# DLRM tower with CIN layers: regrouped scratch DMAs for the gathered embedding rows, and a later schedule for layer 0 and the x0 transpose on the tensor engine

A Trainium2 kernel in raw Bass, reviewed for correctness before it was run.

## The reference

~~~python
import numpy as np
import jax
import jax.numpy as jnp
def _softmax(x, axis=-1):
    return jax.nn.softmax(x, axis=axis)
def _gelu(x):
    return jax.nn.gelu(x, approximate=True)
def _silu(x):
    return jax.nn.silu(x)
def _sigmoid(x):
    return jax.nn.sigmoid(x)
def _layernorm(x, axis=-1, eps=1e-05):
    m = jnp.mean(x, axis=axis, keepdims=True)
    v = jnp.var(x, axis=axis, keepdims=True)
    return (x - m) / jnp.sqrt(v + eps)
def _scatter_add(tgt, idx, src, axis=0):
    return tgt.at[idx].add(src)
def _segment_sum(src, seg, n):
    return jax.ops.segment_sum(src, seg, n)
kernel_name = 'mk_dlrm_tower_d1_rec_r8_4e80d6'
def setup_inputs(seed: int=0):
    np.random.seed(seed)
    _w = jnp.asarray
    def _rec_inputs():
        import jax
        import jax.numpy as jnp
        _tk = jax.random.key(seed)
        dense_ctx = jax.random.normal(jax.random.fold_in(_tk, 190), (512, 16), jnp.float32)
        ids = jnp.stack([jax.random.randint(jax.random.fold_in(_tk, 200 + f), (512,), 0, v, jnp.int32) for f, v in enumerate([1000, 125000, 125000, 1250, 12500, 12500, 12500, 1000, 12500, 1000, 1000, 12500, 125000, 1000, 12500, 1250, 125000, 1250, 1000, 1000, 12500, 1000, 1250, 1250, 125000, 1250, 1000, 12500, 1250, 1000, 12500, 1000, 1250, 12500, 125000, 125000, 1250, 1000, 1250])], axis=1)
        tbl_0 = 0.05 * jax.random.normal(jax.random.fold_in(_tk, 500 + 0), (1000, 16), jnp.float32)
        tbl_1 = 0.05 * jax.random.normal(jax.random.fold_in(_tk, 500 + 1), (125000, 16), jnp.float32)
        tbl_2 = 0.05 * jax.random.normal(jax.random.fold_in(_tk, 500 + 2), (125000, 16), jnp.float32)
        tbl_3 = 0.05 * jax.random.normal(jax.random.fold_in(_tk, 500 + 3), (1250, 16), jnp.float32)
        tbl_4 = 0.05 * jax.random.normal(jax.random.fold_in(_tk, 500 + 4), (12500, 16), jnp.float32)
        tbl_5 = 0.05 * jax.random.normal(jax.random.fold_in(_tk, 500 + 5), (12500, 16), jnp.float32)
        tbl_6 = 0.05 * jax.random.normal(jax.random.fold_in(_tk, 500 + 6), (12500, 16), jnp.float32)
        tbl_7 = 0.05 * jax.random.normal(jax.random.fold_in(_tk, 500 + 7), (1000, 16), jnp.float32)
        tbl_8 = 0.05 * jax.random.normal(jax.random.fold_in(_tk, 500 + 8), (12500, 16), jnp.float32)
        tbl_9 = 0.05 * jax.random.normal(jax.random.fold_in(_tk, 500 + 9), (1000, 16), jnp.float32)
        tbl_10 = 0.05 * jax.random.normal(jax.random.fold_in(_tk, 500 + 10), (1000, 16), jnp.float32)
        tbl_11 = 0.05 * jax.random.normal(jax.random.fold_in(_tk, 500 + 11), (12500, 16), jnp.float32)
        tbl_12 = 0.05 * jax.random.normal(jax.random.fold_in(_tk, 500 + 12), (125000, 16), jnp.float32)
        tbl_13 = 0.05 * jax.random.normal(jax.random.fold_in(_tk, 500 + 13), (1000, 16), jnp.float32)
        tbl_14 = 0.05 * jax.random.normal(jax.random.fold_in(_tk, 500 + 14), (12500, 16), jnp.float32)
        tbl_15 = 0.05 * jax.random.normal(jax.random.fold_in(_tk, 500 + 15), (1250, 16), jnp.float32)
        tbl_16 = 0.05 * jax.random.normal(jax.random.fold_in(_tk, 500 + 16), (125000, 16), jnp.float32)
        tbl_17 = 0.05 * jax.random.normal(jax.random.fold_in(_tk, 500 + 17), (1250, 16), jnp.float32)
        tbl_18 = 0.05 * jax.random.normal(jax.random.fold_in(_tk, 500 + 18), (1000, 16), jnp.float32)
        tbl_19 = 0.05 * jax.random.normal(jax.random.fold_in(_tk, 500 + 19), (1000, 16), jnp.float32)
        tbl_20 = 0.05 * jax.random.normal(jax.random.fold_in(_tk, 500 + 20), (12500, 16), jnp.float32)
        tbl_21 = 0.05 * jax.random.normal(jax.random.fold_in(_tk, 500 + 21), (1000, 16), jnp.float32)
        tbl_22 = 0.05 * jax.random.normal(jax.random.fold_in(_tk, 500 + 22), (1250, 16), jnp.float32)
        tbl_23 = 0.05 * jax.random.normal(jax.random.fold_in(_tk, 500 + 23), (1250, 16), jnp.float32)
        tbl_24 = 0.05 * jax.random.normal(jax.random.fold_in(_tk, 500 + 24), (125000, 16), jnp.float32)
        tbl_25 = 0.05 * jax.random.normal(jax.random.fold_in(_tk, 500 + 25), (1250, 16), jnp.float32)
        tbl_26 = 0.05 * jax.random.normal(jax.random.fold_in(_tk, 500 + 26), (1000, 16), jnp.float32)
        tbl_27 = 0.05 * jax.random.normal(jax.random.fold_in(_tk, 500 + 27), (12500, 16), jnp.float32)
        tbl_28 = 0.05 * jax.random.normal(jax.random.fold_in(_tk, 500 + 28), (1250, 16), jnp.float32)
        tbl_29 = 0.05 * jax.random.normal(jax.random.fold_in(_tk, 500 + 29), (1000, 16), jnp.float32)
        tbl_30 = 0.05 * jax.random.normal(jax.random.fold_in(_tk, 500 + 30), (12500, 16), jnp.float32)
        tbl_31 = 0.05 * jax.random.normal(jax.random.fold_in(_tk, 500 + 31), (1000, 16), jnp.float32)
        tbl_32 = 0.05 * jax.random.normal(jax.random.fold_in(_tk, 500 + 32), (1250, 16), jnp.float32)
        tbl_33 = 0.05 * jax.random.normal(jax.random.fold_in(_tk, 500 + 33), (12500, 16), jnp.float32)
        tbl_34 = 0.05 * jax.random.normal(jax.random.fold_in(_tk, 500 + 34), (125000, 16), jnp.float32)
        tbl_35 = 0.05 * jax.random.normal(jax.random.fold_in(_tk, 500 + 35), (125000, 16), jnp.float32)
        tbl_36 = 0.05 * jax.random.normal(jax.random.fold_in(_tk, 500 + 36), (1250, 16), jnp.float32)
        tbl_37 = 0.05 * jax.random.normal(jax.random.fold_in(_tk, 500 + 37), (1000, 16), jnp.float32)
        tbl_38 = 0.05 * jax.random.normal(jax.random.fold_in(_tk, 500 + 38), (1250, 16), jnp.float32)
        _rk = jax.random.fold_in(_tk, 7)
        W_top1 = 0.05 * jax.random.normal(jax.random.fold_in(_tk, 801), (400, 512), jnp.float32)
        W_top2 = 0.0441942 * jax.random.normal(jax.random.fold_in(_tk, 802), (512, 256), jnp.float32)
        W_top3 = 0.0625 * jax.random.normal(jax.random.fold_in(_tk, 803), (256, 1), jnp.float32)
        b_top1 = jnp.zeros((512,), jnp.float32)
        b_top2 = jnp.zeros((256,), jnp.float32)
        return (dense_ctx, ids, tbl_0, tbl_1, tbl_2, tbl_3, tbl_4, tbl_5, tbl_6, tbl_7, tbl_8, tbl_9, tbl_10, tbl_11, tbl_12, tbl_13, tbl_14, tbl_15, tbl_16, tbl_17, tbl_18, tbl_19, tbl_20, tbl_21, tbl_22, tbl_23, tbl_24, tbl_25, tbl_26, tbl_27, tbl_28, tbl_29, tbl_30, tbl_31, tbl_32, tbl_33, tbl_34, tbl_35, tbl_36, tbl_37, tbl_38, W_top1, b_top1, W_top2, b_top2, W_top3)
    dense_ctx, ids, tbl_0, tbl_1, tbl_2, tbl_3, tbl_4, tbl_5, tbl_6, tbl_7, tbl_8, tbl_9, tbl_10, tbl_11, tbl_12, tbl_13, tbl_14, tbl_15, tbl_16, tbl_17, tbl_18, tbl_19, tbl_20, tbl_21, tbl_22, tbl_23, tbl_24, tbl_25, tbl_26, tbl_27, tbl_28, tbl_29, tbl_30, tbl_31, tbl_32, tbl_33, tbl_34, tbl_35, tbl_36, tbl_37, tbl_38, W_top1, b_top1, W_top2, b_top2, W_top3 = _rec_inputs()
    def _L0_rec_setup():
        import jax, jax.numpy as jnp
        import numpy as np
        B, F0, D = (256, 39, 16)
        CROSS = [128, 128, 128]
        key = jax.random.key(seed)
        k0, k1, k2, k3 = jax.random.split(key, 4)
        inputs = jax.random.normal(k0, (B, F0, D), dtype=jnp.float32)
        f0 = jax.random.normal(k1, (F0 * F0, CROSS[0]), dtype=jnp.float32) * 0.05
        f1 = jax.random.normal(k2, (CROSS[0] * F0, CROSS[1]), dtype=jnp.float32) * 0.05
        f2 = jax.random.normal(k3, (CROSS[1] * F0, CROSS[2]), dtype=jnp.float32) * 0.05
        return {'inputs': inputs, 'f0': f0, 'f1': f1, 'f2': f2}
    _L0_rec_all = _L0_rec_setup()
    _L0_rec_in = {k: v for k, v in _L0_rec_all.items() if k in ('f0', 'f1', 'f2')}
    del _L0_rec_all
    return {'dense_ctx': dense_ctx, 'ids': ids, 'tbl_0': tbl_0, 'tbl_1': tbl_1, 'tbl_2': tbl_2, 'tbl_3': tbl_3, 'tbl_4': tbl_4, 'tbl_5': tbl_5, 'tbl_6': tbl_6, 'tbl_7': tbl_7, 'tbl_8': tbl_8, 'tbl_9': tbl_9, 'tbl_10': tbl_10, 'tbl_11': tbl_11, 'tbl_12': tbl_12, 'tbl_13': tbl_13, 'tbl_14': tbl_14, 'tbl_15': tbl_15, 'tbl_16': tbl_16, 'tbl_17': tbl_17, 'tbl_18': tbl_18, 'tbl_19': tbl_19, 'tbl_20': tbl_20, 'tbl_21': tbl_21, 'tbl_22': tbl_22, 'tbl_23': tbl_23, 'tbl_24': tbl_24, 'tbl_25': tbl_25, 'tbl_26': tbl_26, 'tbl_27': tbl_27, 'tbl_28': tbl_28, 'tbl_29': tbl_29, 'tbl_30': tbl_30, 'tbl_31': tbl_31, 'tbl_32': tbl_32, 'tbl_33': tbl_33, 'tbl_34': tbl_34, 'tbl_35': tbl_35, 'tbl_36': tbl_36, 'tbl_37': tbl_37, 'tbl_38': tbl_38, 'W_top1': W_top1, 'b_top1': b_top1, 'W_top2': W_top2, 'b_top2': b_top2, 'W_top3': W_top3, 'L0_rec_f0': _L0_rec_in['f0'], 'L0_rec_f1': _L0_rec_in['f1'], 'L0_rec_f2': _L0_rec_in['f2']}
def reference(dense_ctx, ids, tbl_0, tbl_1, tbl_2, tbl_3, tbl_4, tbl_5, tbl_6, tbl_7, tbl_8, tbl_9, tbl_10, tbl_11, tbl_12, tbl_13, tbl_14, tbl_15, tbl_16, tbl_17, tbl_18, tbl_19, tbl_20, tbl_21, tbl_22, tbl_23, tbl_24, tbl_25, tbl_26, tbl_27, tbl_28, tbl_29, tbl_30, tbl_31, tbl_32, tbl_33, tbl_34, tbl_35, tbl_36, tbl_37, tbl_38, W_top1, b_top1, W_top2, b_top2, W_top3, L0_rec_f0, L0_rec_f1, L0_rec_f2):
    import jax
    import jax.numpy as jnp
    def _L0_rec_ref(inputs, f0, f1, f2):
        import jax, jax.numpy as jnp
        import numpy as np
        B, F0, D = (256, 39, 16)
        CROSS = [128, 128, 128]
        filters = [f0, f1, f2]
        x0 = inputs
        xk = inputs
        outs = []
        for W in filters:
            b, f, d = x0.shape
            g = xk.shape[1]
            z = jnp.einsum('bfd,bgd->bfgd', x0, xk).reshape(b, f * g, d)
            cur = jnp.einsum('bpd,pm->bmd', z, W)
            outs.append(cur)
            xk = cur
        result = jnp.concatenate(outs, axis=1)
        return jnp.sum(result, axis=-1)
    e = jnp.stack([tbl_0[ids[:, 0]], tbl_1[ids[:, 1]], tbl_2[ids[:, 2]], tbl_3[ids[:, 3]], tbl_4[ids[:, 4]], tbl_5[ids[:, 5]], tbl_6[ids[:, 6]], tbl_7[ids[:, 7]], tbl_8[ids[:, 8]], tbl_9[ids[:, 9]], tbl_10[ids[:, 10]], tbl_11[ids[:, 11]], tbl_12[ids[:, 12]], tbl_13[ids[:, 13]], tbl_14[ids[:, 14]], tbl_15[ids[:, 15]], tbl_16[ids[:, 16]], tbl_17[ids[:, 17]], tbl_18[ids[:, 18]], tbl_19[ids[:, 19]], tbl_20[ids[:, 20]], tbl_21[ids[:, 21]], tbl_22[ids[:, 22]], tbl_23[ids[:, 23]], tbl_24[ids[:, 24]], tbl_25[ids[:, 25]], tbl_26[ids[:, 26]], tbl_27[ids[:, 27]], tbl_28[ids[:, 28]], tbl_29[ids[:, 29]], tbl_30[ids[:, 30]], tbl_31[ids[:, 31]], tbl_32[ids[:, 32]], tbl_33[ids[:, 33]], tbl_34[ids[:, 34]], tbl_35[ids[:, 35]], tbl_36[ids[:, 36]], tbl_37[ids[:, 37]], tbl_38[ids[:, 38]]], axis=1)
    z = _L0_rec_ref(e, L0_rec_f0, L0_rec_f1, L0_rec_f2)
    z = z.reshape(z.shape[0], -1)
    h = jnp.concatenate([z, dense_ctx], axis=1)
    h = jnp.maximum(h @ W_top1 + b_top1, 0.0)
    h = jnp.maximum(h @ W_top2 + b_top2, 0.0)
    y = h @ W_top3
    return y
_drawn_inputs = setup_inputs
def setup_inputs(seed=0):
    import zlib
    import numpy as np
    out = dict(_drawn_inputs(seed))
    spreads = {'b_top1': (0.0, 0.637), 'b_top2': (0.0, 0.274)}
    factors = {'tbl_0': 4.38,
     'tbl_1': 4.949,
     'tbl_2': 4.839,
     'tbl_3': 5.078,
     'tbl_4': 5.089,
     'tbl_5': 4.958,
     'tbl_6': 4.819,
     'tbl_7': 4.879,
     'tbl_8': 4.961,
     'tbl_9': 4.271,
     'tbl_10': 5.291,
     'tbl_11': 4.73,
     'tbl_12': 4.423,
     'tbl_13': 4.569,
     'tbl_14': 4.873,
     'tbl_15': 5.032,
     'tbl_16': 5.255,
     'tbl_17': 5.031,
     'tbl_18': 5.426,
     'tbl_19': 4.802,
     'tbl_20': 4.995,
     'tbl_21': 4.836,
     'tbl_22': 4.703,
     'tbl_23': 4.948,
     'tbl_24': 4.545,
     'tbl_25': 4.762,
     'tbl_26': 4.854,
     'tbl_27': 5.199,
     'tbl_28': 4.668,
     'tbl_29': 4.783,
     'tbl_30': 4.79,
     'tbl_31': 4.122,
     'tbl_32': 4.737,
     'tbl_33': 4.986,
     'tbl_34': 4.676,
     'tbl_35': 4.868,
     'tbl_36': 4.697,
     'tbl_37': 5.135,
     'tbl_38': 4.873,
     'L0_rec_f1': 5.002,
     'L0_rec_f2': 8.0}
    for name, (base, spread) in spreads.items():
        noise = np.random.default_rng([zlib.crc32(name.encode()), seed]).standard_normal(out[name].shape)
        drawn = base * np.exp(spread * noise) if base else spread * noise
        out[name] = jnp.asarray(drawn.astype(out[name].dtype))
    for name, factor in factors.items():
        out[name] = (out[name] * factor).astype(out[name].dtype)
    return out
~~~

## The kernel before

This version passed the check below.

~~~python
from contextlib import ExitStack
import concourse.bass as bass
from concourse import mybir
F32 = mybir.dt.float32
F32R = mybir.dt.float32r
I32 = mybir.dt.int32
ALU = mybir.AluOpType
ACT = mybir.ActivationFunctionType
AX = mybir.AxisListType
B, F, D = 512, 39, 16
M = 128
BB = 32
NBLK = B // BB
COLS = BB * D
TILES = 4
TB = BB // TILES
SHIFTS = (F + 1) // 2
SPT = 3
L0T = -(-SHIFTS // SPT)
ROWS = SPT * F
FPC = 4
CH = -(-F // FPC)
GF = 4
NG = -(-F // GF)
FX = F + 1
PATTERN = ["adaadadaad", "adaadadaad", "adaadadaad", "adaadadaad"]
DIRECT = 2
D_RING, A_RING, P_RING = 2, 3, 4
D_OFF = [sum(p.count("d") for p in PATTERN[:t]) for t in range(TILES + 1)]
A_OFF = [sum(p.count("a") for p in PATTERN[:t]) for t in range(TILES + 1)]
ND, NA = D_OFF[TILES], A_OFF[TILES]
assert ND % D_RING == 0 and NA % A_RING == 0
P_OFF = [A_OFF[t] - DIRECT * t for t in range(TILES + 1)]
NP = P_OFF[TILES]
assert NP % P_RING == 0
ADD_OFF = [P_OFF[t] - t for t in range(TILES + 1)]
NADD = ADD_OFF[TILES]
EARLY_Z0 = 2
Z0_AT = [(0, 1), (0, 2), (0, 3), (1, 1), (1, 2)]
L0_AT = {0: {5: [0], 7: [1], 9: [2]}, 1: {1: [3], 3: [4], 6: [5], 8: [6]}}
GATHERS_AT = [0, 4, 3, 3]
SCR_DMAS, LOAD_DMAS = 8, 6
W2_EARLY = 28
def adds_before_free(p):
    t = max(t for t in range(TILES) if P_OFF[t] <= p)
    return ADD_OFF[t] + max(p - P_OFF[t], 1)
def starts(b):
    return isinstance(b, int) and b == 0
def build(nc, tables, ids, base, w0a, w0b, w1, w2, wt1, bt1, wt2, bt2, wt3, dense, mask, ident, out):
    scratch = nc.dram_tensor("x0_rows", (F + SHIFTS - 1, BB, D), F32, kind="Internal").ap()
    scr_rows = scratch.rearrange("f b d -> f (b d)")
    H1T, H2T = wt1.shape[1] // 128, wt2.shape[1] // 128
    with ExitStack() as ctx:
        def sb(name, shape, dt=F32):
            return ctx.enter_context(nc.sbuf_tensor(name, shape, dt))
        def sem(name):
            return ctx.enter_context(nc.semaphore(name))
        w1h = sb("w1h", [128, F * M], F32R)
        w1l = sb("w1l", [128, F * M], F32R)
        w0s = sb("w0s", [128, L0T, M])
        w2late = sb("w2late", [128, (F - W2_EARLY) * M])
        wt1_sb = sb("wt1_sb", [128, 4, H1T * 128])
        wt2_sb = sb("wt2_sb", [128, H1T, H2T * 128])
        wt3_sb = sb("wt3_sb", [128, H2T])
        bt1_sb = sb("bt1_sb", [128, H1T])
        bt2_sb = sb("bt2_sb", [128, H2T])
        mask_sb = sb("mask_sb", [128, TB])
        ident_sb = sb("ident_sb", [128, ROWS])
        dense_sb = sb("dense_sb", [16, B])
        ids_sb = sb("ids_sb", [128, NBLK * CH], I32)
        base_sb = sb("base_sb", [128, CH], I32)
        idx = sb("idx", [128, CH], I32)
        emb = sb("emb", [128, CH, D])
        x0t = sb("x0t", [128, COLS])
        pairs = sb("pairs", [128, L0T, COLS])
        x1f = sb("x1f", [128, COLS])
        x1h = sb("x1h", [128, COLS], F32R)
        x1l = sb("x1l", [128, COLS], F32R)
        x0c = sb("x0c", [128, TILES, FX])
        prods = sb("prods", [128, P_RING, GF * M])
        parts = sb("parts", [128, 2, 2 + DIRECT, GF * M])
        cur1 = sb("cur1", [128, 2, M])
        x0d = sb("x0d", [128, 2, TB, FX])
        gram = sb("gram", [128, FX, B])
        s0 = sb("s0", [128, B])
        s2 = sb("s2", [128, B])
        y_sb = sb("y_sb", [1, B])
        graw = gram[:, :, :].rearrange("p f b -> p (f b)")
        w1raw = graw[:, 0:F * M]
        w0braw = graw[:, F * M:F * M + L0T * M].rearrange("p (t m) -> p t m", m=M)
        w2early = pairs[:, :, :].rearrange("p t n -> p (t n)")
        h1 = prods[:, 0:H1T, :]
        h2 = parts[:, 0, 0:H2T, :]
        psd = [ctx.enter_context(nc.psum_tensor(f"psd{i}", [128, 512], F32)) for i in range(D_RING)]
        psa = [ctx.enter_context(nc.psum_tensor(f"psa{i}", [128, 512], F32)) for i in range(A_RING)]
        ps0 = ctx.enter_context(nc.psum_tensor("ps0", [128, 512], F32))
        pst = ctx.enter_context(nc.psum_tensor("pst", [128, 512], F32))
        psg = ctx.enter_context(nc.psum_tensor("psg", [128, 512], F32))
        ids_in, w0_in, w1_in, const_in, mlp_in, w2a_in, w2b_in = (
            sem(n) for n in ("ids_in", "w0_in", "w1_in", "const_in", "mlp_in", "w2a_in", "w2b_in"))
        w0_summed = sem("w0_summed")
        w1h_ready = sem("w1h_ready")
        w1l_ready = sem("w1l_ready")
        ones_ready = sem("ones_ready")
        idx_ready = sem("idx_ready")
        gathered = sem("gathered")
        scr_written = sem("scr_written")
        loaded = sem("loaded")
        z0_ready = sem("z0_ready")
        l0_done = sem("l0_done")
        tr_done = sem("tr_done")
        x1f_ready = sem("x1f_ready")
        x1h_ready = sem("x1h_ready")
        x1l_ready = sem("x1l_ready")
        x0c_ready = sem("x0c_ready")
        y_d = sem("y_d")
        y_a = sem("y_a")
        acc_steps = sem("acc_steps")
        act_prods = sem("act_prods")
        pool_adds = sem("pool_adds")
        c1_ready = sem("c1_ready")
        x0d_ready = sem("x0d_ready")
        g2_done = sem("g2_done")
        g2_copied = sem("g2_copied")
        l2_done = sem("l2_done")
        s2_ready = sem("s2_ready")
        h1_done = sem("h1_done")
        h1_ready = sem("h1_ready")
        h2_done = sem("h2_done")
        h2_ready = sem("h2_ready")
        y_done = sem("y_done")
        y_ready = sem("y_ready")
        stored = sem("stored")
        block = ctx.enter_context(nc.Block())
        @block.sync
        def _(sp):
            def rows_to_dram(b):
                sp.wait_ge(gathered, 16 * CH * (b + 1))
                if not starts(b):
                    sp.wait_ge(loaded, 16 * LOAD_DMAS * b)
                for j in range(FPC):
                    n = len(range(j, F, FPC))
                    rows = scratch[j:F:FPC, :, :].rearrange("c b d -> b c d")
                    sp.dma_start(rows, emb[BB * j:BB * j + BB, 0:n, :]).then_inc(scr_written, 16)
                    n = len(range(j, SHIFTS - 1, FPC))
                    rows = scratch[F + j:F + SHIFTS - 1:FPC, :, :].rearrange("c b d -> b c d")
                    sp.dma_start(rows, emb[BB * j:BB * j + BB, 0:n, :]).then_inc(scr_written, 16)
            def load_rows(b):
                sp.wait_ge(scr_written, 16 * SCR_DMAS * (b + 1))
                if not starts(b):
                    sp.wait_ge(l0_done, b)
                    sp.wait_ge(tr_done, b)
                for k in range(SPT):
                    sp.dma_start(x0t[F * k:F * k + F, :], scr_rows[0:F, :]).then_inc(loaded, 16)
                for k in range(SPT):
                    n = len(range(k, SHIFTS, SPT))
                    src = bass.AP(scr_rows.tensor, k * COLS, [[COLS, F], [SPT * COLS, n], [1, COLS]])
                    sp.dma_start(pairs[F * k:F * k + F, 0:n, :], src).then_inc(loaded, 16)
            sp.dma_start(ids_sb[:, :], ids).then_inc(ids_in, 16)
            sp.dma_start(base_sb[:, :], base).then_inc(ids_in, 16)
            sp.dma_start(w0s[0:ROWS, :, :], w0a).then_inc(w0_in, 16)
            sp.dma_start(w0braw[F:ROWS, 0, :], w0b[F:ROWS, 0, :]).then_inc(w0_in, 16)
            sp.dma_start(w0braw[0:ROWS, 1:L0T, :], w0b[:, 1:L0T, :]).then_inc(w0_in, 16)
            sp.dma_start(w1raw.rearrange("g (f m) -> g f m", m=M), w1.rearrange("(f g) m -> g f m", g=128)).then_inc(w1_in, 16)
            rows_to_dram(0)
            load_rows(0)
            rows_to_dram(1)
            load_rows(1)
            rows_to_dram(2)
            load_rows(2)
            with sp.Fori(1, NBLK - 2) as b:
                rows_to_dram(b + 2)
                load_rows(b + 2)
            w2v = w2.rearrange("(f g) m -> g f m", g=128)
            sp.dma_start(w2late[:, :].rearrange("g (f m) -> g f m", m=M), w2v[:, W2_EARLY:F, :]).then_inc(w2b_in, 16)
            sp.dma_start(wt1_sb[:, 0:3, :], wt1[0:384, :].rearrange("(k p) n -> p k n", p=128)).then_inc(mlp_in, 16)
            sp.dma_start(wt1_sb[0:16, 3, :], wt1[384:400, :]).then_inc(mlp_in, 16)
            sp.dma_start(wt2_sb[:, :, :], wt2.rearrange("(k p) n -> p k n", p=128)).then_inc(mlp_in, 16)
            sp.wait_ge(l0_done, NBLK)
            sp.dma_start(w2early.rearrange("g (f m) -> g f m", m=M), w2v[:, 0:W2_EARLY, :]).then_inc(w2a_in, 16)
            sp.wait_ge(y_ready, 1)
            sp.dma_start(out.rearrange("b o -> o b"), y_sb[:, :]).then_inc(stored, 16)
            sp.wait_ge(stored, 16)
        @block.gpsimd
        def _(pool):
            def row_numbers(b, at):
                if not starts(b):
                    pool.wait_ge(scr_written, 16 * SCR_DMAS * b)
                pool.tensor_tensor(idx[:, :], ids_sb[:, at], base_sb[:, :], ALU.add).then_inc(idx_ready, 1)
            def gather(c):
                n = BB * min(FPC, F - FPC * c)
                pool.indirect_dma_start(emb[0:n, c, :], None, tables,
                                        bass.IndirectOffsetOnAxis(idx[0:n, c:c + 1], 0)).then_inc(gathered, 16)
            def block_of(b, gather_ahead, at=None):
                c = 0
                for t in range(TILES):
                    T = b * TILES + t
                    n_adds = ADD_OFF[t + 1] - ADD_OFF[t]
                    for k in range(max(n_adds, GATHERS_AT[t])):
                        if gather_ahead and t == 0 and k == n_adds - 1:
                            row_numbers(b + 3, at)
                        if k == 1:
                            pool.wait_ge(x0c_ready, T + 1)
                            if t >= 2 or not starts(b):
                                pool.wait_ge(g2_done, T - 1)
                            pool.tensor_tensor(x0d[:, t % 2, :, :],
                                               x0c[:, t, :].unsqueeze(1).to_broadcast([128, TB, FX]),
                                               mask_sb[:, :].unsqueeze(2).to_broadcast([128, TB, FX]),
                                               ALU.mult).then_inc(x0d_ready, 1)
                        if k < n_adds:
                            p = P_OFF[t] + k + 1
                            if k == 0:
                                if t >= 2 or not starts(b):
                                    pool.wait_ge(c1_ready, T - 1)
                            else:
                                pool.wait_ge(pool_adds, b * NADD + ADD_OFF[t] + k)
                            pool.wait_ge(act_prods, b * NA + A_OFF[t] + k + 2)
                            first = prods[:, (p - 1) % P_RING, :] if k == 0 else parts[:, t % 2, 1, :]
                            if gather_ahead and t == 1 and k == 0:
                                pool.wait_ge(idx_ready, b + 4)
                            pool.tensor_tensor(parts[:, t % 2, 1, :], first, prods[:, p % P_RING, :],
                                               ALU.add).then_inc(pool_adds, 1)
                        if gather_ahead and k < GATHERS_AT[t]:
                            gather(c)
                            c += 1
            pool.wait_ge(ids_in, 32)
            for b in range(3):
                row_numbers(b, slice(b * CH, b * CH + CH))
                pool.wait_ge(idx_ready, b + 1)
                for c in range(CH):
                    gather(c)
                if b == 0:
                    pool.memset(x0c[:, :, F:FX], 1.0).then_inc(ones_ready, 1)
            pool.wait_ge(ones_ready, 1)
            pool.wait_ge(const_in, 16 * 5)
            block_of(0, True, slice(3 * CH, 4 * CH))
            with pool.Fori(1, NBLK - 3) as b:
                block_of(b, True, bass.ds((b + 3) * CH, CH))
            block_of(NBLK - 3, False)
            block_of(NBLK - 2, False)
            block_of(NBLK - 1, False)
        @block.vector
        def _(dve):
            def z0(b, k):
                if k == 0:
                    dve.wait_ge(loaded, 16 * LOAD_DMAS * (b + 1))
                rows = F * len(range(SPT * k, min(SPT * k + SPT, SHIFTS)))
                dve.tensor_tensor(pairs[0:rows, k, :], x0t[0:rows, :], pairs[0:rows, k, :], ALU.mult).then_inc(z0_ready, 1)
            def low_part(b, t):
                dve.wait_ge(x1h_ready, b * TILES + t + 1)
                c = slice(128 * t, 128 * t + 128)
                dve.tensor_tensor(x1l[:, c], x1f[:, c], x1h[:, c].bitcast(F32), ALU.subtract).then_inc(x1l_ready, 1)
            def sum_cur0(b, at):
                dve.wait_ge(x1f_ready, b + 1)
                dve.tensor_reduce(s0[:, at], x1f[:, :].rearrange("p (b d) -> p b d", d=D), AX.X, ALU.add)
            def finish_tile(T, t):
                if not isinstance(T, int) or T >= 2:
                    dve.wait_ge(g2_done, T - 1)
                dve.tensor_reduce(cur1[:, t % 2, :],
                                  parts[:, t % 2, :, :].rearrange("p k (j m) -> p m (k j)", m=M),
                                  AX.X, ALU.add).then_inc(c1_ready, 1)
            def block_of(b, ahead, ahead2, at=None):
                for t in range(TILES):
                    T = b * TILES + t
                    groups = [g for g in range(NG) if PATTERN[t][g] == "d"]
                    for n, g in enumerate(groups):
                        d = D_OFF[t] + n
                        y = psd[d % D_RING]
                        G = b * ND + d
                        dve.wait_ge(y_d, G + 1)
                        if n == 0:
                            dve.wait_ge(x0c_ready, T + 1)
                            dve.tensor_tensor(parts[:, t % 2, 0, :].rearrange("p (j m) -> p j m", m=M),
                                              y[:, :].rearrange("p (j m) -> p j m", m=M),
                                              x0c[:, t, GF * g:GF * g + GF].unsqueeze(2).to_broadcast([128, GF, M]),
                                              ALU.mult).then_inc(acc_steps, 2)
                        else:
                            nf = min(GF, F - GF * g)
                            for j in range(nf):
                                if j == 0:
                                    dve.wait_ge(acc_steps, 2 * G - 1)
                                if j == 2:
                                    dve.wait_ge(acc_steps, 2 * G)
                                acc = parts[:, t % 2, 0, M * j:M * j + M]
                                op = dve.scalar_tensor_tensor(acc, y[:, M * j:M * j + M],
                                                              x0c[:, t, GF * g + j:GF * g + j + 1], acc,
                                                              ALU.mult, ALU.add)
                                if j in (1, nf - 1):
                                    op.then_inc(acc_steps, 1)
                        if n == 0:
                            tp = (t - 1) % TILES
                            bp = b if t else b - 1
                            if t or not starts(b):
                                dve.wait_ge(act_prods, bp * NA + A_OFF[tp + 1])
                                dve.wait_ge(pool_adds, bp * NADD + ADD_OFF[tp + 1])
                                dve.wait_ge(acc_steps, 2 * (bp * ND + D_OFF[tp + 1]))
                                finish_tile(T - 1, tp)
                        if t == 1 and n == 3:
                            low_part(b, TILES - 1)
                        if ahead and (t, n) in Z0_AT:
                            z0(b + 1, EARLY_Z0 + Z0_AT.index((t, n)))
                        if t == 2 and ahead and n == 2:
                            sum_cur0(b + 1, at)
                        if t == 2 and ahead and n == 3:
                            low_part(b + 1, 0)
                            low_part(b + 1, 1)
                        if t == 3 and ahead and n == 1:
                            low_part(b + 1, 2)
                        if ahead2 and t == 3 and 0 < n <= EARLY_Z0:
                            z0(b + 2, n - 1)
            dve.memset(w0braw[0:F, 0, :], 0.0).then_inc(w0_summed, 1)
            dve.wait_ge(w0_summed, 1)
            dve.wait_ge(w0_in, 48)
            dve.tensor_tensor(w0s[0:ROWS, :, :], w0s[0:ROWS, :, :], w0braw[0:ROWS, :, :], ALU.add).then_inc(w0_summed, 1)
            third = F * M // 3
            for k in range(3):
                c = slice(k * third, (k + 1) * third)
                dve.wait_ge(w1h_ready, k + 1)
                dve.tensor_tensor(w1l[:, c], w1raw[:, c], w1h[:, c].bitcast(F32), ALU.subtract).then_inc(w1l_ready, 1)
            for k in range(L0T):
                z0(0, k)
            sum_cur0(0, slice(0, BB))
            for t in range(3):
                low_part(0, t)
            for k in range(EARLY_Z0):
                z0(1, k)
            block_of(0, True, True, slice(BB, 2 * BB))
            with dve.Fori(1, NBLK - 2) as b:
                block_of(b, True, True, bass.ds((b + 1) * BB, BB))
            block_of(NBLK - 2, True, False, slice((NBLK - 1) * BB, NBLK * BB))
            block_of(NBLK - 1, False, False)
            dve.wait_ge(act_prods, NBLK * NA)
            dve.wait_ge(pool_adds, NBLK * NADD)
            dve.wait_ge(acc_steps, 2 * NBLK * ND)
            finish_tile(NBLK * TILES - 1, TILES - 1)
        @block.scalar
        def _(act):
            def load_cur0(b):
                act.wait_ge(l0_done, b + 1)
                if not starts(b):
                    act.wait_ge(x1l_ready, b * TILES)
                act.activation(x1f[:, :], ps0[:, :], ACT.Copy).then_inc(x1f_ready, 1)
                act.wait_ge(x1f_ready, b + 1)
            def high_part(b, t):
                c = slice(128 * t, 128 * t + 128)
                if not starts(b):
                    act.wait_ge(y_d, (b - 1) * ND + D_OFF[t + 1])
                act.activation(x1h[:, c], x1f[:, c], ACT.Copy).then_inc(x1h_ready, 1)
            def scalars(b, t):
                act.wait_ge(tr_done, b + 1)
                if not starts(b):
                    act.wait_ge(acc_steps, 2 * ((b - 1) * ND + D_OFF[t + 1]))
                    act.wait_ge(x0d_ready, (b - 1) * TILES + t + 1)
                act.activation(x0c[:, t, 0:F], pst[:, ROWS * t:ROWS * t + F], ACT.Copy).then_inc(x0c_ready, 1)
            def gram_out(T, at):
                act.wait_ge(g2_done, T + 1)
                act.activation(gram[:, :, at], psg[:, 0:TB * FX].rearrange("p (b f) -> p f b", f=FX),
                               ACT.Copy).then_inc(g2_copied, 1)
            def block_of(b, ahead):
                for t in range(TILES):
                    T = b * TILES + t
                    groups = [g for g in range(NG) if PATTERN[t][g] == "a"]
                    for n, g in enumerate(groups):
                        a = A_OFF[t] + n
                        y = psa[a % A_RING]
                        act.wait_ge(y_a, b * NA + a + 1)
                        if n == 0:
                            act.wait_ge(x0c_ready, T + 1)
                        if n < len(groups) - DIRECT:
                            p = P_OFF[t] + n
                            dst = prods[:, p % P_RING, :]
                            if p >= P_RING:
                                act.wait_ge(pool_adds, b * NADD + adds_before_free(p - P_RING))
                            elif not starts(b):
                                act.wait_ge(pool_adds, (b - 1) * NADD + adds_before_free(p - P_RING + NP))
                        else:
                            dst = parts[:, t % 2, 2 + n - (len(groups) - DIRECT), :]
                            if t >= 2 or not starts(b):
                                act.wait_ge(c1_ready, T - 1)
                        for j in range(GF):
                            op = act.activation(dst[:, M * j:M * j + M], y[:, M * j:M * j + M], ACT.Copy,
                                                scale=x0c[:, t, GF * g + j:GF * g + j + 1])
                        op.then_inc(act_prods, 1)
                        if n == 1 and (t >= 2 or not starts(b)):
                            at = (slice((T - 2) * TB, (T - 1) * TB) if isinstance(T, int)
                                  else bass.ds((T - 2) * TB, TB))
                            gram_out(T - 2, at)
                        if t == 0 and n == 0:
                            high_part(b, 3)
                        if t == 0 and n == 2:
                            scalars(b, 3)
                        if t == 2 and ahead:
                            if n == 2:
                                load_cur0(b + 1)
                            if n == 3:
                                high_part(b + 1, 0)
                                scalars(b + 1, 0)
                            if n == 4:
                                high_part(b + 1, 1)
                            if n == 5:
                                scalars(b + 1, 1)
                        if t == 3 and ahead:
                            if n == 2:
                                high_part(b + 1, 2)
                            if n == 3:
                                scalars(b + 1, 2)
            act.dma_start(ident_sb[0:ROWS, :], ident).then_inc(const_in, 16)
            act.dma_start(mask_sb[:, :], mask).then_inc(const_in, 16)
            act.dma_start(bt1_sb[:, :], bt1).then_inc(const_in, 16)
            act.dma_start(bt2_sb[:, :], bt2).then_inc(const_in, 16)
            act.dma_start(wt3_sb[:, :], wt3).then_inc(const_in, 16)
            act.dma_start(dense_sb[:, :], dense).then_inc(mlp_in, 16)
            act.wait_ge(w1_in, 16)
            third = F * M // 3
            for k in range(3):
                c = slice(k * third, (k + 1) * third)
                act.activation(w1h[:, c], w1raw[:, c], ACT.Copy).then_inc(w1h_ready, 1)
            load_cur0(0)
            for t in range(3):
                high_part(0, t)
            act.wait_ge(w1l_ready, 3)
            for t in range(3):
                scalars(0, t)
            block_of(0, True)
            with act.Fori(1, NBLK - 2) as b:
                block_of(b, True)
            block_of(NBLK - 2, True)
            block_of(NBLK - 1, False)
            for T in range(NBLK * TILES - 2, NBLK * TILES):
                gram_out(T, slice(T * TB, (T + 1) * TB))
            act.wait_ge(l2_done, 1)
            act.activation(s2[:, :], psg[:, :], ACT.Copy).then_inc(s2_ready, 1)
            act.wait_ge(const_in, 16 * 5)
            act.wait_ge(pool_adds, NBLK * NADD)
            for m, y in enumerate([ps0, pst, psa[0], psa[1]][:H1T]):
                act.wait_ge(h1_done, m + 1)
                act.activation(h1[:, m, :], y[:, :], ACT.Relu, bias=bt1_sb[:, m:m + 1]).then_inc(h1_ready, 1)
            for m in range(H2T):
                act.wait_ge(h2_done, m + 1)
                act.activation(h2[:, m, :], psd[m][:, :], ACT.Relu, bias=bt2_sb[:, m:m + 1]).then_inc(h2_ready, 1)
            act.wait_ge(y_done, 1)
            act.activation(y_sb[:, :], psg[0:1, :], ACT.Copy).then_inc(y_ready, 1)
        @block.tensor
        def _(pe):
            def layer0(b, k):
                if k == 0 and not starts(b):
                    pe.wait_ge(x1f_ready, b)
                pe.wait_ge(z0_ready, b * L0T + k + 1)
                rows = F * len(range(SPT * k, min(SPT * k + SPT, SHIFTS)))
                op = pe.matmul(ps0[:, :], w0s[0:rows, k, :], pairs[0:rows, k, :], start=(k == 0), stop=(k == L0T - 1))
                if k == L0T - 1:
                    op.then_inc(l0_done, 1)
            def turn_x0(b):
                pe.wait_ge(loaded, 16 * LOAD_DMAS * (b + 1))
                if not starts(b):
                    pe.wait_ge(x0c_ready, b * TILES)
                for t in range(TILES):
                    op = pe.transpose(pst[:, ROWS * t:ROWS * t + ROWS], x0t[0:ROWS, 128 * t:128 * t + 128], ident_sb[0:ROWS, :])
                op.then_inc(tr_done, 1)
            def grams(T, t):
                pe.wait_ge(c1_ready, T + 1)
                pe.wait_ge(x0d_ready, T + 1)
                if not isinstance(T, int) or T > 0:
                    pe.wait_ge(g2_copied, T)
                pe.matmul(psg[:, 0:TB * FX], cur1[:, t % 2, :], x0d[:, t % 2, :, :].rearrange("p b f -> p (b f)"),
                          start=True, stop=True).then_inc(g2_done, 1)
            def block_of(b, ahead):
                for t in range(TILES):
                    T = b * TILES + t
                    d, a = D_OFF[t], A_OFF[t]
                    hi, lo = x1h[:, 128 * t:128 * t + 128], x1l[:, 128 * t:128 * t + 128]
                    pe.wait_ge(x1h_ready, T + 1)
                    pe.wait_ge(x1l_ready, T + 1)
                    for g in range(NG):
                        n = M * min(GF, F - GF * g)
                        c = slice(GF * M * g, GF * M * g + n)
                        if PATTERN[t][g] == "d":
                            y, full = psd[d % D_RING], y_d
                            if d >= D_RING or not starts(b):
                                pe.wait_ge(acc_steps, 2 * (b * ND + d - D_RING + 1))
                            d += 1
                        else:
                            y, full = psa[a % A_RING], y_a
                            if a >= A_RING or not starts(b):
                                pe.wait_ge(act_prods, b * NA + a - A_RING + 1)
                            a += 1
                        pe.matmul(y[:, 0:n], hi, w1h[:, c], start=True, stop=False)
                        pe.matmul(y[:, 0:n], hi, w1l[:, c], start=False, stop=False)
                        pe.matmul(y[:, 0:n], lo, w1h[:, c], start=False, stop=True).then_inc(full, 1)
                        if ahead:
                            for k in L0_AT.get(t, {}).get(g, []):
                                layer0(b + 1, k)
                            if t == 1 and g == 4:
                                turn_x0(b + 1)
                        if g == NG - 1 and (t or not starts(b)):
                            grams(T - 1, (t - 1) % TILES)
            pe.wait_ge(w0_summed, 2)
            pe.wait_ge(const_in, 16 * 5)
            for k in range(L0T):
                layer0(0, k)
            turn_x0(0)
            pe.wait_ge(w1h_ready, 3)
            pe.wait_ge(w1l_ready, 3)
            block_of(0, True)
            with pe.Fori(1, NBLK - 2) as b:
                block_of(b, True)
            block_of(NBLK - 2, True)
            block_of(NBLK - 1, False)
            grams(NBLK * TILES - 1, TILES - 1)
            pe.wait_ge(w2a_in, 16)
            pe.wait_ge(w2b_in, 16)
            pe.wait_ge(g2_copied, NBLK * TILES)
            for f in range(F):
                w = w2early[:, M * f:M * f + M] if f < W2_EARLY else w2late[:, M * (f - W2_EARLY):M * (f - W2_EARLY) + M]
                op = pe.matmul(psg[:, :], w, gram[:, f, :], start=(f == 0), stop=(f == F - 1))
            op.then_inc(l2_done, 1)
            pe.wait_ge(mlp_in, 16 * 4)
            banks = [ps0, pst, psa[0], psa[1]][:H1T]
            for m, y in enumerate(banks):
                c = slice(128 * m, 128 * m + 128)
                pe.matmul(y[:, :], wt1_sb[:, 0, c], s0[:, :], start=True, stop=False)
                pe.matmul(y[:, :], wt1_sb[:, 1, c], gram[:, F, :], start=False, stop=False)
                pe.matmul(y[:, :], wt1_sb[0:16, 3, c], dense_sb[:, :], start=False, stop=False)
            pe.wait_ge(s2_ready, 1)
            for m, y in enumerate(banks):
                c = slice(128 * m, 128 * m + 128)
                pe.matmul(y[:, :], wt1_sb[:, 2, c], s2[:, :], start=False, stop=True).then_inc(h1_done, 1)
            for k in range(H1T):
                pe.wait_ge(h1_ready, k + 1)
                for m in range(H2T):
                    op = pe.matmul(psd[m][:, :], wt2_sb[:, k, 128 * m:128 * m + 128], h1[:, k, :],
                                   start=(k == 0), stop=(k == H1T - 1))
                    if k == H1T - 1:
                        op.then_inc(h2_done, 1)
            for k in range(H2T):
                pe.wait_ge(h2_ready, k + 1)
                op = pe.matmul(psg[0:1, :], wt3_sb[:, k:k + 1], h2[:, k, :], start=(k == 0), stop=(k == H2T - 1))
            op.then_inc(y_done, 1)
def kernel(**inputs):
    import numpy as np
    import concourse.bacc as bacc
    from concourse.bass_utils import run_bass_kernel_spmd
    nc = bacc.Bacc("TRN2", target_bir_lowering=False, num_devices=1)
    arr = {k: np.asarray(v) for k, v in inputs.items()}
    tabs = [arr[f"tbl_{f}"] for f in range(F)]
    start = np.concatenate([[0], np.cumsum([t.shape[0] for t in tabs])])[:F]
    ids = np.concatenate([arr["ids"], arr["ids"][:, 0:CH * FPC - F]], axis=1)
    ids = ids.reshape(NBLK, BB, CH, FPC).transpose(3, 1, 0, 2).reshape(128, NBLK * CH)
    first_row = np.zeros(CH * FPC, np.int32)
    first_row[:F] = start
    base = np.repeat(first_row.reshape(CH, FPC).T, BB, axis=0)
    f_of = np.arange(SPT * L0T * F).reshape(SPT * L0T, F) % F
    g_of = (f_of + np.arange(SPT * L0T)[:, None]) % F
    w0 = arr["L0_rec_f0"]
    def by_tile(rows):
        return np.ascontiguousarray(w0[rows.reshape(-1)].reshape(L0T, ROWS, M).transpose(1, 0, 2))
    samples = np.arange(128)[:, None] // D == np.arange(TB)[None, :]
    arrays = {
        "tables": np.concatenate(tabs, axis=0),
        "ids_by_block": np.ascontiguousarray(ids),
        "first_rows": np.ascontiguousarray(base.astype(np.int32)),
        "w0_pairs": by_tile(f_of * F + g_of),
        "w0_mirrored": by_tile(g_of * F + f_of),
        "w1": arr["L0_rec_f1"],
        "w2": arr["L0_rec_f2"],
        "w_top1": arr["W_top1"],
        "b_top1": np.ascontiguousarray(arr["b_top1"].reshape(-1, 128).T),
        "w_top2": arr["W_top2"],
        "b_top2": np.ascontiguousarray(arr["b_top2"].reshape(-1, 128).T),
        "w_top3": np.ascontiguousarray(arr["W_top3"].reshape(-1, 128).T),
        "dense": np.ascontiguousarray(arr["dense_ctx"].T),
        "sample_mask": samples.astype(np.float32),
        "identity": np.eye(ROWS, dtype=np.float32),
    }
    args = [nc.dram_tensor(k, v.shape, mybir.dt.from_np(v.dtype), kind="ExternalInput").ap() for k, v in arrays.items()]
    out = nc.dram_tensor("out_0", (B, 1), F32, kind="ExternalOutput").ap()
    build(nc, *args, out)
    result = run_bass_kernel_spmd(nc, [arrays], core_ids=[0])
    return result.results[0]["out_0"]
~~~

## The change

The change cuts the DMAs issued per block. The gathered embeddings go to the DRAM scratch in three transfers instead of eight, since a partition number of `emb` times `D` is already the address inside a group of four scratch rows. The three copies of x0 come back in one transfer whose source repeats with a zero step, so a block loads in four DMAs instead of six. The first five layer 0 matmuls and the x0 transposes of the next block move one group later on the tensor engine, so that their operands are more likely to be ready.

~~~diff
--- before.py
+++ after.py
@@ -36,19 +36,21 @@
 ADD_OFF = [P_OFF[t] - t for t in range(TILES + 1)]
 NADD = ADD_OFF[TILES]
 EARLY_Z0 = 2
 Z0_AT = [(0, 1), (0, 2), (0, 3), (1, 1), (1, 2)]
-L0_AT = {0: {5: [0], 7: [1], 9: [2]}, 1: {1: [3], 3: [4], 6: [5], 8: [6]}}
+L0_AT = {0: {6: [0], 8: [1]}, 1: {0: [2], 2: [3], 4: [4], 6: [5], 8: [6]}}
 GATHERS_AT = [0, 4, 3, 3]
-SCR_DMAS, LOAD_DMAS = 8, 6
+LAST = BB * (F - FPC * (CH - 1))
+assert BB * FPC == 128 and SHIFTS % FPC == 0
+SCR_DMAS, LOAD_DMAS = 3, 4
 W2_EARLY = 28
 def adds_before_free(p):
     t = max(t for t in range(TILES) if P_OFF[t] <= p)
     return ADD_OFF[t] + max(p - P_OFF[t], 1)
 def starts(b):
     return isinstance(b, int) and b == 0
 def build(nc, tables, ids, base, w0a, w0b, w1, w2, wt1, bt1, wt2, bt2, wt3, dense, mask, ident, out):
-    scratch = nc.dram_tensor("x0_rows", (F + SHIFTS - 1, BB, D), F32, kind="Internal").ap()
+    scratch = nc.dram_tensor("x0_rows", (F + SHIFTS, BB, D), F32, kind="Internal").ap()
     scr_rows = scratch.rearrange("f b d -> f (b d)")
     H1T, H2T = wt1.shape[1] // 128, wt2.shape[1] // 128
     with ExitStack() as ctx:
         def sb(name, shape, dt=F32):
@@ -133,26 +135,24 @@
         stored = sem("stored")
         block = ctx.enter_context(nc.Block())
         @block.sync
         def _(sp):
+            def rows_at(row, parts, n):
+                return bass.AP(scr_rows.tensor, row * COLS, [[D, parts], [FPC * COLS, n], [1, D]])
             def rows_to_dram(b):
                 sp.wait_ge(gathered, 16 * CH * (b + 1))
                 if not starts(b):
                     sp.wait_ge(loaded, 16 * LOAD_DMAS * b)
-                for j in range(FPC):
-                    n = len(range(j, F, FPC))
-                    rows = scratch[j:F:FPC, :, :].rearrange("c b d -> b c d")
-                    sp.dma_start(rows, emb[BB * j:BB * j + BB, 0:n, :]).then_inc(scr_written, 16)
-                    n = len(range(j, SHIFTS - 1, FPC))
-                    rows = scratch[F + j:F + SHIFTS - 1:FPC, :, :].rearrange("c b d -> b c d")
-                    sp.dma_start(rows, emb[BB * j:BB * j + BB, 0:n, :]).then_inc(scr_written, 16)
+                sp.dma_start(rows_at(0, 128, CH - 1), emb[:, 0:CH - 1, :]).then_inc(scr_written, 16)
+                sp.dma_start(rows_at(FPC * (CH - 1), LAST, 1), emb[0:LAST, CH - 1:CH, :]).then_inc(scr_written, 16)
+                sp.dma_start(rows_at(F, 128, SHIFTS // FPC), emb[:, 0:SHIFTS // FPC, :]).then_inc(scr_written, 16)
             def load_rows(b):
                 sp.wait_ge(scr_written, 16 * SCR_DMAS * (b + 1))
                 if not starts(b):
                     sp.wait_ge(l0_done, b)
                     sp.wait_ge(tr_done, b)
-                for k in range(SPT):
-                    sp.dma_start(x0t[F * k:F * k + F, :], scr_rows[0:F, :]).then_inc(loaded, 16)
+                src = bass.AP(scr_rows.tensor, 0, [[0, SPT], [COLS, F], [1, COLS]])
+                sp.dma_start(x0t[0:ROWS, :], src).then_inc(loaded, 16)
                 for k in range(SPT):
                     n = len(range(k, SHIFTS, SPT))
                     src = bass.AP(scr_rows.tensor, k * COLS, [[COLS, F], [SPT * COLS, n], [1, COLS]])
                     sp.dma_start(pairs[F * k:F * k + F, 0:n, :], src).then_inc(loaded, 16)
@@ -489,9 +489,9 @@
                         pe.matmul(y[:, 0:n], lo, w1h[:, c], start=False, stop=True).then_inc(full, 1)
                         if ahead:
                             for k in L0_AT.get(t, {}).get(g, []):
                                 layer0(b + 1, k)
-                            if t == 1 and g == 4:
+                            if t == 1 and g == 5:
                                 turn_x0(b + 1)
                         if g == NG - 1 and (t or not starts(b)):
                             grams(T - 1, (t - 1) % TILES)
             pe.wait_ge(w0_summed, 2)
~~~

## The check

The check is the build for the chip, then a run in the instruction-level simulator with its race detector on. The run must end, and the outputs must be finite and agree with the reference within bounds. The ways it can end:

A. it passes
B. a data race: two accesses to the same memory (SBUF, PSUM or DRAM) that nothing orders, a PSUM bank conflict among them
C. a semaphore race: a wait that different increments can meet, or an increment or clear that is not ordered with a wait and can change what the wait sees
D. deadlock or hang: instructions wait on each other for ever, whether the build finds the cycle, the simulator stops, or the run times out
E. NaN or inf turns up in an output or on the way
F. wrong values: finite, but they differ from the reference by more than the check allows
G. a read of memory that was never written or still holds another tile's data, or an access out of bounds
H. the build refuses the kernel: no space, an operand or instruction that the hardware rules do not allow, or a check of the builder such as low-precision accumulation
I. the chip stops the program with an error

## The review, before the run

Constants: F=39, SHIFTS=20, CH=10, FPC=4, COLS=512, D=16, L0T=7, ROWS=117, LAST=96. Both parts of the new assert hold (32·4=128, 20%4=0).

**Store addresses.** Partition p of `emb` is 32j+b and chunk c holds field 4c+j. The scratch element is (4c+j)·512+16b = 16p+2048c, which is what `[[D, parts], [FPC * COLS, n], [1, D]]` walks.
- The first DMA covers rows 0–35.
- The second covers rows 36–38, with 96 partitions of chunk 9.
- The third covers rows 39–58, which repeat fields 0–19.
- The three ranges are disjoint.
- The last element of the third is 39·512+127·16+4·2048+15 = 59·512−1, the end of the enlarged tensor `(F + SHIFTS, BB, D)`.
- `emb[96:128, 9]`, which no gather writes, is not read.

**Load addresses.** The `pairs` source reads at most row 1+38+18=57, which is written. Row 58 is written and never read. `x0t` gets rows 0–38 three times, in the order of partitions 39k+f, as before.

**Counts.** `scr_written` rises by 3·16 per block, and SP and `row_numbers` both wait on `16 * SCR_DMAS`. `loaded` rises by 4·16, and SP, `z0` and `turn_x0` all use `16 * LOAD_DMAS`. No literal of the old counts remains.

**Semaphore sharing.** Every wait is for a complete batch.
- `rows_to_dram(b)` waits for `loaded` at 64b, so two load batches never overlap.
- `load_rows(b)` waits for `scr_written` at 48(b+1), so two store batches never overlap.

**Reuse of buffers.**
- `emb`: gathers for block b follow `row_numbers(b)`, which waits for `scr_written` at 48b.
- Scratch: it is rewritten only after the previous loads have landed.
- `x0t` and `pairs`: `load_rows` waits for `l0_done` and `tr_done` at b. `l0_done` covers DVE's reads of `x0t` through `z0_ready`, and `tr_done` covers the transposes.

**Tensor engine order.** Layer 0 pieces 0–3 move to (0,6), (0,8), (1,0) and (1,2). Pieces 4–6 stay at (1,4), (1,6) and (1,8). All seven are still present in order, so `start` and `stop` on `ps0` are right.

DVE makes pieces 2–6 at d-groups (0,1), (0,2), (0,3), (1,1) and (1,2), which are g=4, 6, 9 of t=0 and g=4, 6 of t=1. Each follows a `y_d` that PE has posted before it waits for that piece. The tightest is piece 6: g=6 of t=1 is posted first, and the wait comes after g=8. Pieces 0 and 1 are made a block earlier. No cycle appears.

**Transpose.** `turn_x0` moves to (1,5). Its wait for `x0c_ready` at 4(b+1) is met by `scalars(b, 3)` on ACT at t=0, n=2. The consumer `scalars(b+1, 0)` comes at t=2. `tr_done` is still raised before `l0_done` at (1,8), so `load_rows` gains no new wait. `pst` and `ps0` each have their own bank; the eight PSUM tensors fill the eight banks.

**Numerics.** Operands and order of accumulation are unchanged.

**Least trusted place.** `sp.dma_start(x0t[0:ROWS, :], src)` pairs a [117, 512] destination with a [3, 39, 512] source. Element counts match (59,904), and flat order gives the wanted layout. Every other `dma_start` here has equal shapes on both sides, so a strict shape check in the builder would refuse this one. The Trainium skill's DMA page describes a leading zero-step broadcast as legal, at the cost of engines: 3 and 117 share k=3, so it is slow but correct. It also says k is derived from each pattern's slowest dim, which suggests that the two sides need not have the same dims. The destination takes its partitions from dim 0 alone, as required.

Chances: A 80%, B 4%, C 2%, D 2%, E 1%, F 2%, G 1%, H 7%, I 1%.

Forecast: A

## The result

The version passed the check.

## Which parts matter

Each of these was run through the same check:

- the change without its part at lines 141 to 147 (from `for j in range(FPC):`) of the kernel before: failed with a semaphore race ("SemaphoreRace: Pool (I-186) waits for semaphore $113 scr_written >= 48, which can be met by SP (I-59) (incremented it to 16), SP (I-60) (incremented it to 32), SP (I-61) (incremented it to 48) and also by SP (I-64) (incremented it to 96), SP (I-65) (incremented it to 112), SP (I-66) (incremented it to 128): on hardware the wait may pass after either.")
- the change without its part at lines 153 to 154 (from `for k in range(SPT):`) of the kernel before: read memory that it had not written, or went out of bounds ("RuntimeError: Attempt to read data for sbuf tensor pairs (id: 23) accessed memory that's partially uninitialized")

## Why

The kernel holds because the DMA counts and the constants that the waits use changed together, and because the new access patterns cover all the bytes of the old ones that are read. The first is shown by the two runs with a part left out. The second rests on arithmetic and on the pass.

**Store count against `SCR_DMAS`.** `rows_to_dram` now issues three DMAs, so `scr_written` rises by 3·16 = 48 per block. SP and Pool both wait on `16 * SCR_DMAS`, so each wait asks for whole batches. With the old loop of eight stores put back and the constant left at 3, a batch raises the semaphore to 128 while the first wait is for 48. The detector named it: "Pool (I-186) waits for semaphore $113 scr_written >= 48, which can be met by" SP stores that brought it to 48 "and also by" stores that brought it to 128. Counting `16 * SCR_DMAS * b` with b=1, that wait is the one in the `row_numbers(1)` call. It is meant to protect `emb` until the stores have read it, and any three of eight would have satisfied it.

**Load count against `LOAD_DMAS`.** A load batch is now one DMA into `x0t` and three into `pairs`, 4·16 = 64. With the three separate `x0t` loads restored, a batch is six DMAs and reaches 96, but `dve.wait_ge(loaded, 16 * LOAD_DMAS * (b + 1))` still passes at 64. The run ended on a read of `pairs` that was "partially uninitialized". That fits four completed DMAs out of six: three for `x0t` and one third of the partitions of `pairs`. Which four had landed is inferred, since the message does not say.

**One batch at a time.** A cumulative wait is safe only if no later batch can add to it early. `sp.wait_ge(loaded, 16 * LOAD_DMAS * b)` keeps stores of block b behind all earlier loads, and `sp.wait_ge(scr_written, 16 * SCR_DMAS * (b + 1))` keeps loads behind all stores.

**Store addresses.** Partition 32j+b, chunk c goes to element 16p + 2048c, which is row 4c+j, sample b. The last row group is cut to `LAST` = 96 partitions, so the part of `emb[:, CH - 1]` that no gather writes stays unread. The third store ends at row 58, and the scratch was enlarged to 59 rows. With the old 58 rows its last row would lie outside the tensor (not run).

**The repeated source.** `[[0, SPT], [COLS, F], [1, COLS]]` against `x0t[0:ROWS, :]` has different dims but equal element counts, 59,904. The build took it, and the outputs agree with the reference.

**Layer 0 and the transpose.** `L0_AT` still issues pieces 0 to 6 in order, ending at group 8 of tile 1, so `start`, `stop` and the place of `l0_done` in the program stay put. DVE makes piece 6 after the d-group at g=6 of tile 1, and PE reaches its wait for that piece after g=8. `turn_x0` at group 5 still precedes `l0_done` and the first use of the new `pst` at tile 2.

The evidence does not isolate the schedule change, the enlarged scratch or the new assert: no run left those out alone. Nothing shown measures speed.

## On a chip

The pass leaves open how the broadcast load with unequal dims behaves on a chip. The Trainium skill's DMA page says a leading zero-stride broadcast of c copies confines a DMA to at most c engines, three here, so a slow `x0t` load is expected rather than a wrong one; that is an inference from the page, and no chip run is shown.

## The review in hindsight

The forecast of A was right. The steps that the two runs bear out were the counts, "`scr_written` rises by 3·16 per block" and "`loaded` rises by 4·16", checked against every wait, together with "No literal of the old counts remains." Both runs with a part left out failed exactly where such a count and its constant disagree.

The "Semaphore sharing" step also mattered, because equal totals alone would not keep two batches apart.

One suspicion was closed less firmly than the rest. For the [117, 512] against [3, 39, 512] DMA, the review argued from element counts and from the rule for choosing engines, which does not show what the builder accepts. It said so by keeping 7% on H and naming this as the least trusted place. The pass settles it for the build and the simulator.

One statement of the review was wrong without effect on the forecast: "Pieces 4–6 stay" does not hold for piece 4, which moved from group 3 to group 4 of tile 1. The new positions that the review checked are the right ones.

## What to carry to other kernels

When DMAs are merged or split, recount the increments per batch and check every wait that uses the constant, on every engine. A wait below the batch total can show up as a semaphore race in one place and as an unwritten read in another, as the two runs here did. Then check that no later batch can add to the semaphore before the earlier one has landed in full, since the DMA page warns that a count shared by transfers in flight does not tell which of them landed.
